# A change to a kernel

A Trainium2 kernel in Tile. Each change is traced through the code before it is run; then its result is given, and at the end why.

## The inputs

From the reference program:

~~~python
kernel_name = 'mk_gnn_resnorm_d1_gnn_r16_466f2a'
~~~

The reference program's inputs, by name, type and shape:

~~~text
x: float32 [3125, 128]
src: int32 [100000]
dst: int32 [100000]
edge_type_5: int32 [100000]
L0_gnn_W_Q: float32 [5, 8, 128, 16]
L0_gnn_W_K: float32 [5, 8, 128, 16]
L0_gnn_W_V: float32 [5, 8, 128, 16]
L0_gnn_attn_bias: float32 [5, 8]
L0_gnn_out_proj_w: float32 [128, 128]
L0_gnn_out_proj_b: float32 [128]
L0_gnn_ln_gamma: float32 [128]
L0_gnn_ln_beta: float32 [128]
~~~

## The kernel

This version passes the check below. Parts that the changes do not touch are left out, as marked.

~~~python
from contextlib import ExitStack
import concourse.bass as bass
import concourse.tile as tile
from concourse import mybir
from concourse._compat import with_exitstack
from concourse.masks import make_identity
F32 = mybir.dt.float32
BF16 = mybir.dt.bfloat16
I32 = mybir.dt.int32
AF = mybir.ActivationFunctionType
ALU = mybir.AluOpType
AX = mybir.AxisListType
PSUM = bass.MemoryType.PSUM
DRAM = bass.MemoryType.DRAM
P = 128
N = 3125
NT = 25
NP = NT * P
R = 5
HEADS = 8
HD = 16
H = 128
E = 100000
C = 782
EP = P * C
NROW = R * NP
QW = H + HEADS
KVW = 2 * H
SW = H + 2 * HEADS
J = 34
NG = C // J
LN_EPS = 1e-5
BIG = 1e30
NEG4 = -4e9
GE = 512
T = GE // P
NGR = -(-E // GE)
HG = 99
HR = NGR - HG
G3 = 3
STEPS = [G3] * ((NGR - 4) // G3) + [2, 2]
NST = len(STEPS)
G0 = [sum(STEPS[:k]) for k in range(NST + 1)]
AT = [(k, i) for k in range(NST) for i in range(STEPS[k])]
WN = 25
WR = WN * R
RH = 3
QN = 8
QR = QN * R
NTILE = -(-E // P)
LANES = R * HEADS
L3 = G3 * LANES
SEG = 64
WIDE = GE + 2 * SEG
MW = WIDE + 1
PADS = GE - SEG - (E - (NGR - 1) * GE) + (2 * HG - NGR) * (GE - SEG)
PW = H + HEADS
FAR = 4000
AHEAD = 3
KVB = 6
KVA = 3
SHUT = -(2.0 ** 126)
# ... lines 63 to 79 left out
):
    nc = tc.nc
    flag = ctx.enter_context(tc.tile_pool(name="flag", bufs=1))
    n_bad_i = flag.tile([1, 1], I32, name="n_bad_i")
# ... lines 84 to 89 left out
    with tc.If(n_bad > 0):
        general_path(
            tc, x, src, dst, edge_type, w_q, w_k, w_v, attn_bias, out_w, out_b, gamma, beta, out
        )
assert G0[-1] == NGR
def slack(b):
    n = min(P * b, N)
    e = E * n / N
    return int(5.0 * max(e * (1 - e / E), 0.0) ** 0.5) + 16 if 0 < n < N else 0
def full_at(b):
    last = P * E // N * (b + 1) + slack(b + 1)
    return -(-min(E, last) // GE) - 1 if b < NT - 1 else NGR - 1
def block_of(g):
    return min(
        b for b in range(NT)
        if b == NT - 1 or P * E // N * (b + 1) - slack(b + 1) >= min(E, (g + 1) * GE)
    )
def windowed_path(
    tc, n_bad_i, x, src, dst, edge_type, w_q, w_k, w_v, attn_bias, out_w, out_b, gamma, beta, out
):
    nc = tc.nc
    ctx = ExitStack()
    const = ctx.enter_context(tc.tile_pool(name="const", bufs=1))
    dram = ctx.enter_context(tc.tile_pool(name="dram", bufs=1, space=DRAM))
    kv_d = dram.tile([((NT - 1) * P + 64) * R, KVW], F32, name="kv_d")
    q_d = dram.tile([NP * R * 3, H], BF16, name="q_d")
    key_d = dram.tile([NGR, GE], BF16, name="key_d")
    msk_d = dram.tile([NGR, MW], BF16, name="msk_d")
    def keep(name, shape, dt=F32):
        return const.tile(shape, dt, name=name)
    idx = keep("idx", [P, T, NGR], I32)
    nkey = keep("nkey", [P, T, NGR])
    over = keep("over", [P, NGR, R])
# ... lines 123 to 132 left out
    def kv_tile(i):
        pool = ctx.enter_context(tc.tile_pool(name=f"kvp{i}", bufs=1))
        return pool.tile([P, T * G3, KVW], F32, name=f"kv{i}")
    early = [kv_tile(i) for i in range(KVA)]
    pre = ExitStack()
    load = pre.enter_context(tc.tile_pool(name="load", bufs=1))
    pps = pre.enter_context(tc.tile_pool(name="pps", bufs=1, space=PSUM))
    work = pre.enter_context(tc.tile_pool(name="work", bufs=2))
# ... lines 141 to 143 left out
    xn = keep("xn", [P, NT, H])
    nc.vector.memset(xn[:, NT - 1, :], 0.0)
    fr = load.tile([1, NGR * T], I32, name="fr")
    nc.vector.memset(fr[:, NTILE:], 0)
    wn = load.tile([2 * R * HEADS, H * HD], F32, name="wn")
    wnq = load.tile([R * HEADS, H * HD], F32, name="wnq")
    def load_x(c0, c1):
        nc.sync.dma_start(
            xn[:, c0:c1, :], x[c0 * P : c1 * P].rearrange("(i p) h -> p i h", p=P)
        )
# ... lines 154 to 168 left out
    def load_rows(name, a, pad):
        t = load.tile([HG, 2, GE], I32, name=name)
        nc.vector.memset(t[:, 1, :], pad)
        nc.sync.dma_start(t[:, 0, :], a[: HG * GE].rearrange("(g i) -> g i", i=GE))
        nc.sync.dma_start(
            t[: HR - 1, 1, :], a[HG * GE : (NGR - 1) * GE].rearrange("(g i) -> g i", i=GE)
        )
        rest = E - (NGR - 1) * GE
        nc.gpsimd.dma_start(
            t[HR - 1 : HR, 1, :rest], a[(NGR - 1) * GE :].rearrange("(g i) -> g i", g=1)
        )
        return t
    mid = SEG + 1
    dst_w = load.tile([HG, 2, mid + GE + SEG], I32, name="dst_w")
    nc.vector.memset(dst_w[:, 1, :], FAR)
    nc.vector.memset(dst_w[:, 0, :mid], -1)
    def rows_of(first, n):
        return bass.AP(
            tensor=dst.tensor, offset=dst.offset + first * GE - mid, ap=[[GE, n], [1, mid + GE + SEG]]
        )
# ... lines 189 to 193 left out
    rest = E - (NGR - 1) * GE
# ... lines 195 to 205 left out
    lr = load.tile([1, NGR], I32, name="lr")
# ... lines 207 to 212 left out
    base = load.tile([HG, 2], I32, name="base")
    def iota(name, pattern, n, base=0, mult=0, dt=F32, pool=const):
        t = pool.tile([P, n], dt, name=name)
        nc.gpsimd.iota(
            t, pattern=pattern, base=base, channel_multiplier=mult,
            allow_small_or_imprecise_dtypes=True,
        )
        return t
# ... lines 221 to 234 left out
    lo = load.tile([1, NGR], F32, name="lo")
    hi = load.tile([1, NGR], F32, name="hi")
# ... lines 237 to 244 left out
    def turn(b):
        tp = pps.tile([P, P], F32, name="tp", tag="tr", bufs=2)
        nc.tensor.transpose(tp, xn[:, b, :], ident)
        xT = work.tile([P, P], F32, name="xT", bufs=6)
        (nc.scalar.copy if b in (1, 3) else nc.vector.tensor_copy)(xT, tp)
        return xT
    xT = {b: turn(b) for b in range(4)}
    wkv = load.tile([P, R, 2, H], F32, name="wkv")
    kv_to = wkv.rearrange("h r s (k d) -> h s r k d", d=HD)
    q_to = wq.rearrange("h r (k d) -> h r k d", d=HD)
    for n, d0 in enumerate(range(0, HD, 4)):
        wp = pps.tile([P, 4, 2, R, HEADS], F32, name="wp", tag="pr", bufs=4)
# ... lines 257 to 265 left out
    def query_weights(d0):
        wp = pps.tile([P, 8, R, HEADS], F32, name="wpq", tag="wp", bufs=2)
        for d in range(8):
            nc.tensor.transpose(
                wp[:, d].rearrange("h r k -> h (r k)"), wnq[:, d0 + d :: HD],
                ident[: R * HEADS, : R * HEADS],
            )
        nc.scalar.copy(q_to[:, :, :, d0 : d0 + 8], wp.rearrange("h d r k -> h r k d"))
    frf = load.tile([1, NGR], F32, name="frf")
    gap = load.tile([P, NGR], F32, name="gap")
    def begins():
        nc.vector.tensor_copy(frf, fr[:, ::T])
        nc.vector.tensor_copy(first, fr[:, ::T])
        nc.vector.tensor_scalar_mul(first15, fr, float(R * 3))
        fp = pps.tile([P, NGR], F32, name="fp", tag="tr", bufs=2)
        nc.tensor.matmul(fp, ones[0:1, :], frf, start=True, stop=True)
        firsts = load.tile([P, NGR], F32, name="firsts")
        nc.vector.tensor_copy(firsts, fp)
        nc.vector.memset(gap[:, 0:1], 0.0)
        nc.vector.tensor_tensor(
            gap[:, 1:], firsts[:, 1:], firsts[:, : NGR - 1], op=ALU.subtract
        )
    def spills():
        nc.vector.scalar_tensor_tensor(
            gap[:, 1:], gap[:, 1:], float(R), nkey[:, T - 1, : NGR - 1],
            op0=ALU.mult, op1=ALU.add,
        )
        nc.vector.tensor_tensor(
            over,
            gap[:, :, None].to_broadcast([P, NGR, R]),
            nrel[:, None, :].to_broadcast([P, NGR, R]),
            op=ALU.is_equal,
        )
    row_in = keep("row_in", [P, 1])
    gather_heads = keep("gather_heads", [P, G3, HEADS])
    def lanes():
        third = load.tile([P, 2], I32, name="third")
# ... lines 303 to 315 left out
    def table(b, xT):
        n_ = P if b < NT - 1 else 64
        kvs = work.tile([P, R * 2, H], F32, name="kvs", bufs=3)
        wf = wkv.rearrange("h r s c -> h (r s) c")
        for n, (c0, c1) in enumerate(((0, 4), (4, 8), (8, 10))):
            pr = pps.tile([P, 4, H], F32, name="pr", tag="pr", bufs=4)
# ... lines 322 to 332 left out
    kvrow = load.tile([HG, 2, GE], F32, name="kvrow")
    keyr = load.tile([HG, 2, GE], F32, name="keyr")
    near = load.tile([HG, 2, T], F32, name="near")
    typr = load.tile([HG, 2, GE], F32, name="typr")
    def keys_a():
        nc.vector.tensor_copy(base, dst_r[:, :, 0])
        basef = load.tile([HG, 2], F32, name="basef")
        nc.vector.tensor_copy(basef, base)
        for s in range(2):
            nc.vector.tensor_scalar(
                keyr[:, s, :], dst_r[:, s, :], basef[:, s : s + 1], float(R),
                op0=ALU.subtract, op1=ALU.mult,
            )
        nc.vector.tensor_copy(near, keyr[:, :, ::P])
    def to_rows(rows, t):
        nc.scalar.dma_start(rows[:HG, :], t[:, 0])
        for p0, p1 in ((0, HR - 1), (HR - 1, HR)):
            nc.scalar.dma_start(rows[HG + p0 : HG + p1, :], t[p0:p1, 1])
    def keys_b():
        nc.vector.tensor_tensor(keyr, keyr, typ_r, op=ALU.add)
        keyb = load.tile([HG, 2, GE], BF16, name="keyb")
        nc.vector.tensor_tensor(
            keyb.rearrange("g s (t i) -> g (s t) i", i=P),
            keyr.rearrange("g s (t i) -> g (s t) i", i=P),
            near.rearrange("g s t -> g (s t)")[:, :, None].to_broadcast([HG, 2 * T, P]),
            op=ALU.subtract,
        )
        to_rows(key_d, keyb)
    def keys_c():
        nc.vector.scalar_tensor_tensor(
            kvrow.rearrange("g s i -> g (s i)"), src_r.rearrange("g s i -> g (s i)"), float(R),
            typ_r.rearrange("g s i -> g (s i)"), op0=ALU.mult, op1=ALU.add,
        )
        nc.scalar.copy(typr, typ_r)
    msk = load.tile([HG, 2, MW], BF16, name="msk")
    def masks_a():
        nc.vector.memset(msk[:, :, WIDE:], -BIG)
        nc.vector.tensor_tensor(
            msk[:, :, :WIDE], dst_w[:, :, :WIDE], dst_w[:, :, 1 : WIDE + 1], op=ALU.not_equal
        )
    def masks_b():
        nc.vector.tensor_scalar_mul(msk[:, :, :WIDE], msk[:, :, :WIDE], -BIG)
        to_rows(msk_d, msk)
    def along(a, s, put):
        ep = pps.tile([P, T, HG], F32, name="ep", tag="wp", bufs=2)
        for t in range(T):
            nc.tensor.transpose(ep[:, t, :], a[:, s, t * P : (t + 1) * P], ident[:HG, :HG])
        n = HR if s else HG
        put(ep[:, :, :n], slice(s * HG, s * HG + n), n)
    def put_idx(ep, g, n):
        nc.vector.tensor_copy(idx[:, :, g], ep)
    def put_key(ep, g, n):
        nc.scalar.mul(nkey[:, :, g], ep, -1.0)
    def turn_types(s):
        ep = pps.tile([P, T, HG], F32, name="ep", tag="wp", bufs=2)
        for t in range(T):
            nc.tensor.transpose(ep[:, t, :], typr[:, s, t * P : (t + 1) * P], ident[:HG, :HG])
        return ep
    def put_typ(ep, s, r):
        done, g0, n = 0, s * HG, HR if s else HG
        while done < n:
            k0 = AT[g0 + done][0]
            i = STEPS[k0]
            m = min(sum(c == i for c in STEPS[k0:]), (n - done) // i)
            nc.vector.tensor_scalar(
                shut[:, k0 : k0 + m, r, : T * i].rearrange("p k (t i) -> p k t i", i=i),
                ep[:, :, done : done + m * i].rearrange("p t (k i) -> p k t i", i=i),
                float(r), SHUT, op0=ALU.not_equal, op1=ALU.mult,
            )
            done += m * i
    def sorted_rows():
        srt = load.tile([HG, 2, GE], BF16, name="srt")
        nc.vector.tensor_tensor(
            srt[:, :, : GE - 1], dst_r[:, :, : GE - 1], dst_r[:, :, 1:], op=ALU.is_gt
        )
        nc.vector.tensor_reduce(vio[:HG, 0:1], srt[:, :, : GE - 1], AX.XY, ALU.add)
    def short_rows():
        lng = load.tile([HG, 2, GE - SEG], BF16, name="lng")
        nc.vector.tensor_tensor(
            lng, dst_r[:, :, : GE - SEG], dst_r[:, :, SEG:], op=ALU.is_equal
        )
        nc.vector.tensor_reduce(vio[:HG, 1:2], lng, AX.XY, ALU.add)
    def sorted_ends():
        lrf = load.tile([1, 2, NGR], F32, name="lrf")
# ... lines 417 to 430 left out
    def short_tiles():
        spans = load.tile([HG, 2, T], F32, name="spans")
# ... lines 433 to 439 left out
        last = load.tile([1, 1], F32, name="last")
# ... lines 441 to 446 left out
    def checks():
        vp = pps.tile([P, 8], F32, name="vp", tag="tr", bufs=2)
        nc.tensor.matmul(vp, ones, vio, start=True, stop=True)
        nc.vector.tensor_reduce(vio[:, 0:1], vp, AX.X, ALU.add)
        nc.vector.tensor_scalar_add(n_bad_i, vio[0:1, 0:1], -float(PADS + 1))
    typ_ep = {}
    def types(s, rs):
        def run():
            if s not in typ_ep:
                typ_ep[s] = turn_types(s)
            for r in rs:
                put_typ(typ_ep[s], s, r)
        return run
# ... lines 460 to 489 left out
    def store_rows(b, q3):
        nc.sync.dma_start(
            q_d[b * P * R * 3 : (b + 1) * P * R * 3, :].rearrange("(p c) h -> p (c h)", c=3 * R),
            q3.rearrange("p r s h -> p (r s h)"),
        )
    first_q = 4
    tps, xts, prs = [], [], []
    for b in range(first_q):
        tp = pps.tile([P, P], F32, name="tp", tag="tr", bufs=2)
        nc.tensor.transpose(tp, xn[:, b, :], ident)
        xt = work.tile([P, P], F32, name="xT", bufs=6)
        nc.scalar.copy(xt, tp)
        q3 = work.tile([P, R, 3, H], BF16, name="q3", bufs=3)
        for c0, c1 in ((0, RH), (RH, R)):
            n_ = c1 - c0
            pr = pps.tile([P, 4, H], F32, name="pr", tag="pr", bufs=4)
            nc.tensor.matmul(pr[:, :n_], xt, wq[:, c0:c1, :], start=True, stop=True)
            nc.scalar.copy(q3[:, c0:c1, 0, :], pr[:, :n_])
            rem = work.tile([P, RH, H], F32, name="rem", bufs=2)
# ... lines 509 to 523 left out
    ow = load.tile([P, H], F32, name="ow")
# ... lines 525 to 532 left out
    op_ = pps.tile([P, P], F32, name="op_", tag="tr", bufs=2)
# ... lines 534 to 536 left out
    ps = ctx.enter_context(tc.tile_pool(name="ps", bufs=1, space=PSUM))
    kvs_ = early + [kv_tile(i) for i in range(KVA, KVB)]
    flow = ctx.enter_context(tc.tile_pool(name="flow", bufs=2))
    live = {}
    def groups(k):
        return range(G0[k], G0[k + 1]) if 0 <= k < NST else ()
    def starts(table, a, b, engine):
        _, at = nc.values_load_multi_w_load_instructions(
            table[0:1, a:b],
            engines=[engine],
            min_val=0,
            max_val=(N - 1) * (R * 3 if table is first15 else 1),
            skip_runtime_bounds_check_because="destinations are nodes",
        )
        return at
    SPE, ACTE = mybir.EngineType.SP, mybir.EngineType.Activation
    def gather(k):
        kv, n = kvs_[k % KVB], len(groups(k))
        for i, g in enumerate(groups(k)):
            for t in range(-(-min(GE, E - g * GE) // P)):
                nc.gpsimd.indirect_dma_start(
                    out=kv[:, t * n + i, :], out_offset=None, in_=kv_d[:, :],
                    in_offset=bass.IndirectOffsetOnAxis(ap=idx[:, t, g : g + 1], axis=0),
                )
    def turn_q(b):
        tp = ps.tile([P, P], F32, name="tp", tag="fin")
        nc.tensor.transpose(tp, xn[:, b, :], ident)
        live["tp", b] = tp
    def turned(b):
        live["xT", b] = xT = flow.tile([P, P], F32, name="xTq", bufs=1)
        nc.scalar.copy(xT, live.pop(("tp", b)))
    def queries(b, c0, c1):
        if c0 == 0:
            live["q3", b] = flow.tile([P, R, 3, H], BF16, name="q3", bufs=1)
        pr = ps.tile([P, c1 - c0, H], F32, name="prq", tag="fin")
        nc.tensor.matmul(pr, live["xT", b], wq[:, c0:c1, :], start=True, stop=True)
        live["pr", b, c0] = pr, live["q3", b][:, c0:c1], c1 - c0
    def first_part(b, c0):
        pr, q3, n = live["pr", b, c0]
        nc.scalar.copy(q3[:, :, 0, :], pr)
    def remainder(b, c0):
        pr, q3, n = live.pop(("pr", b, c0))
        nc.vector.tensor_tensor(pr, pr, q3[:, :, 0, :], op=ALU.subtract)
        live["rem", b, c0] = pr, q3
    def second_part(b, c0):
        rem, q3 = live["rem", b, c0]
        nc.scalar.copy(q3[:, :, 1, :], rem)
    def third_part(b, c0):
        rem, q3 = live.pop(("rem", b, c0))
        nc.vector.tensor_tensor(q3[:, :, 2, :], rem, q3[:, :, 1, :], op=ALU.subtract)
    def store_q(b):
        live.pop(("xT", b))
        store_rows(b, live.pop(("q3", b)))
    def fetch(k):
        gs = groups(k)
        n = len(gs)
        kt = flow.tile([3 * QR, G3, GE], BF16, name="kt", bufs=2)
# ... lines 594 to 597 left out
        qw = flow.tile([3 * QR, T * G3, H], BF16, name="qw", bufs=3)
# ... lines 599 to 602 left out
    def fetch_masks(k):
        n = len(groups(k))
        live["mk", k] = mk = flow.tile([L3, MW], BF16, name="mk", bufs=3)
        rows = msk_d[G0[k] : G0[k] + n]
        nc.sync.dma_start(
            mk[: n * LANES, :],
            bass.AP(tensor=rows.tensor, offset=rows.offset, ap=[[MW, n], [0, LANES], [1, MW]]),
        )
    def spot(k):
        n = len(groups(k))
        hot = flow.tile([3 * QR, G3, GE], BF16, name="hot", bufs=2)
        nc.vector.tensor_scalar(
            hot[:, :n], live.pop(("kt", k))[:, :n], row_in[: 3 * QR], None, op0=ALU.is_equal
        )
        live["hot", k] = hot
    def spread_q(k):
        hot, qw, n = live.pop(("hot", k)), live.pop(("qw", k)), len(groups(k))
        live["qe", k] = qe = ps.tile([P, T * G3, H], F32, name="qe")
        for i in range(n):
            for t in range(T):
                nc.tensor.matmul(
                    qe[:, t * n + i, :], hot[:, i, t * P : (t + 1) * P], qw[:, t * n + i, :],
                    start=True, stop=True,
                )
    def heads(a):
        return a.rearrange("p g (k d) -> p g k d", d=HD)
    def products(k):
        n = T * len(groups(k))
        kv, qe = kvs_[k % KVB], live.pop(("qe", k))
        live["prod", k] = prod = flow.tile([P, T * G3, H], F32, name="prod", bufs=1)
        nc.vector.tensor_tensor(prod[:, :n], kv[:, :n, :H], qe[:, :n], op=ALU.mult)
    def lanes_of(k):
        if ("lx", k) not in live:
            live["lx", k] = flow.tile([P, T * (G3 + 1), R, HEADS], F32, name="lx", bufs=3)
        return live["lx", k]
    def near(a, k, p, i):
        q = slice(p, p + SEG)
        nc.vector.tensor_tensor(
            a,
            live["lg", k][q, i : i + 1, :].to_broadcast([SEG, R, HEADS]),
            shut[q, k, :, i : i + 1].to_broadcast([SEG, R, HEADS]),
            op=ALU.add,
        )
    def logits(k):
        n = len(groups(k))
        lg = ps.tile([P, T * G3 * HEADS], F32, name="lg", tag="small")
        lg = live["lg", k] = lg[:, : T * n * HEADS].rearrange("p (t k) -> p t k", k=HEADS)
        nc.vector.tensor_reduce(lg, heads(live.pop(("prod", k))[:, : T * n]), AX.X, ALU.add)
        if k:
            near(lanes_of(k - 1)[:SEG, len(groups(k - 1)) + 1], k, 0, 0)
        else:
            nc.vector.memset(lanes_of(0)[P - SEG :, (T - 1) * (G3 + 1)], 0.0)
        lx = lanes_of(k)
        nc.vector.tensor_tensor(
            lx.rearrange("p (t j) r k -> p t j r k", t=T)[:, :, 1 : n + 1],
            lg[:, :, None, :].to_broadcast([P, T * n, R, HEADS]).rearrange(
                "p (t i) r k -> p t i r k", t=T
            ),
            shut[:, k, :, : T * n].rearrange("p r n -> p n r")[:, :, :, None].to_broadcast(
                [P, T * n, R, HEADS]
            ).rearrange("p (t i) r k -> p t i r k", t=T),
            op=ALU.add,
        )
        del live["lg", k]
    def pass_on(k):
        n = len(groups(k))
        if k + 1 < NST:
            nc.scalar.copy(
                lanes_of(k + 1)[P - SEG :, (T - 1) * (G3 + 1)],
                live["lx", k][P - SEG :, (T - 1) * (G3 + 1) + n],
            )
        else:
            nc.vector.memset(live["lx", k][:SEG, n + 1], 0.0)
    def turned_lanes(k, c, p, w, j):
        n = len(groups(k))
        nc.tensor.transpose(
            live["lt", k][: n * LANES, c : c + w],
            live["lx", k][p : p + w, j : j + n].rearrange("p g r k -> p (g r k)"),
            ident[p : p + w, p : p + w],
        )
    def turn_logits(k):
        live["lt", k] = ps.tile([L3, 4 * GE // 2], F32, name="lt")
        for t in range(T):
            turned_lanes(k, 2 * SEG + t * P, 0, P, t * (G3 + 1) + 1)
        turned_lanes(k, SEG, P - SEG, SEG, (T - 1) * (G3 + 1))
    def turn_next(k):
        turned_lanes(k, 2 * SEG + GE, 0, SEG, 2)
        del live["lx", k]
    def keep_logits(k):
        n = len(groups(k)) * LANES
        ls = flow.tile([L3, GE], F32, name="ls", bufs=3)
        nc.scalar.copy(ls[:n], live["lt", k][:n, 2 * SEG : 2 * SEG + GE])
        live["ls", k] = ls
    def scans(k):
        n = len(groups(k)) * LANES
        mk, lt = live.pop(("mk", k)), live["lt", k][:n, SEG : SEG + WIDE]
        nc.vector.tensor_tensor_scan(
            lt, mk[:n, :WIDE], lt, -BIG, op0=ALU.add, op1=ALU.max
        )
        nc.vector.tensor_tensor_scan(
            lt[:, ::-1], mk[:n, WIDE:0:-1], lt[:, ::-1], -BIG, op0=ALU.add, op1=ALU.max
        )
    def less_max(k):
        n = len(groups(k)) * LANES
        lt, ls = live.pop(("lt", k)), live["ls", k]
        nc.vector.scalar_tensor_tensor(
            ls[:n], lt[:n, 2 * SEG : 2 * SEG + GE], floor[:n], ls[:n],
            op0=ALU.max, op1=ALU.subtract,
        )
    def exps(k):
        n = len(groups(k)) * LANES
        ls = live["ls", k]
        nc.scalar.activation(ls[:n], ls[:n], AF.Exp, scale=-0.25)
    def turn_exps(k):
        n = len(groups(k))
        ls = live.pop(("ls", k))
        ex = ps.tile([P, T * G3, HEADS], F32, name="ex", tag="small")[:, : T * n]
        for t in range(T):
            nc.tensor.matmul(
                ex[:, t * n : (t + 1) * n], ls[: n * LANES, t * P : (t + 1) * P],
                gather_heads[: n * LANES, :n], start=True, stop=True,
            )
        live["ex", k] = ex
    def weights(k):
        n = T * len(groups(k))
        wv = flow.tile([P, T * G3, PW], F32, name="wv")
        nc.scalar.copy(wv[:, :n, H:], live["ex", k])
        live["wv", k] = wv
    def weigh(k):
        n = T * len(groups(k))
        wv, kv, ex = live["wv", k], kvs_[k % KVB], live.pop(("ex", k))
        nc.vector.tensor_tensor(
            heads(wv[:, :n, :H]), heads(kv[:, :n, H:]),
            ex[:, :, :, None].to_broadcast([P, n, HEADS, HD]), op=ALU.mult,
        )
    def places(g):
        at = flow.tile([P, T, WR], F32, name="at", bufs=5)
        for t in range(T):
            nc.scalar.activation(
                at[:, t, :], row_at[:, :WR], AF.Abs, bias=nkey[:, t, g : g + 1], scale=1.0
            )
        nc.scalar.activation(at, at, AF.Relu, bias=1.0, scale=-1.0)
        live["at", g] = at
    def sums(g):
        k, i = AT[g]
        n = len(groups(k))
        if i == 0:
            live["both", k] = ps.tile([P, G3 * (PW + HEADS)], F32, name="both")
        pp = total(k)[:, i]
        at, wv = live.pop(("at", g)), live["wv", k]
        for t in range(T):
            if g and t == T - 1:
                last, j = AT[g - 1]
                nc.tensor.matmul(
                    pp[:R], over[:, g, :], live["wv", last][:, t * len(groups(last)) + j, :],
                    start=False, stop=False,
                )
            nc.tensor.matmul(
                pp[:WR], at[:, t, :], wv[:, t * n + i, :], start=(t == 0), stop=(t == T - 1)
            )
        if i == 0:
            live.pop(("wv", k - 1), None)
    def total(k):
        return live["both", k][:, : G3 * PW].rearrange("p (g c) -> p g c", g=G3)
    def norm(k):
        n, pp = len(groups(k)), total(k)
        tot = live["both", k][:, G3 * PW :].rearrange("p (g c) -> p g c", g=G3)[:WR, :n]
        nc.vector.tensor_scalar_add(tot, pp[:WR, :n, H:PW], 1e-12)
        den = flow.tile([WR, G3, HEADS], F32, name="den", bufs=1)[:, :n]
        nc.vector.reciprocal(den, tot)
        o5 = flow.tile([WR, G3, H], F32, name="o5")
        nc.vector.tensor_tensor(
            o5[:, :n].rearrange("p g (k d) -> p g k d", d=HD),
            pp[:WR, :n, :H].rearrange("p g (k d) -> p g k d", d=HD),
            den[:, :, :, None].to_broadcast([WR, n, HEADS, HD]),
            op=ALU.mult,
        )
        live["o5", k] = o5
        live.pop(("both", k))
    def relations(k):
        o5 = live.pop(("o5", k))
        live["nodes", k] = nodes = ps.tile([P, G3, WN], F32, name="nodes", tag="fin")
        for i, g in enumerate(groups(k)):
            nc.tensor.matmul(nodes[:, i], o5[:, i], rsum[:WR], start=True, stop=True)
    def by_node(k):
        for i, f in enumerate(starts(first, G0[k], G0[k + 1], ACTE)):
            nc.scalar.copy(oT[:, bass.ds(f, WN)], live["nodes", k][:, i])
    def project(b):
        n = min(P, N - b * P)
        pj = ps.tile([P, H], F32, name="pj", tag="fin")
        nc.tensor.matmul(pj[:n], oT[:, b * P : b * P + n], out_wT, start=True, stop=False)
        nc.tensor.matmul(pj[:n], ones[0:1, :n], lift, start=False, stop=True)
        live["pj", b] = pj
    def pair():
        return flow.tile([P, 2, nc.vector.BN_AGGR_DIM], F32, name="mv", bufs=4)
    def moments(mv, h, n):
        stats = flow.tile([P, nc.vector.BN_STATS_DIM], F32, name="stats")
        nc.vector.bn_stats(stats[:n], h)
        nc.vector.bn_aggr(mv[:n], stats[:n])
    def residual(b):
        n = min(P, N - b * P)
        if ("mv", b) not in live:
            live["mv", b] = pair()
            nc.vector.memset(live["mv", b], 0.0)
        xb = xn[:, b, :]
        nc.vector.tensor_tensor(xb[:n], xb[:n], beta_t[:n], op=ALU.add)
        h = flow.tile([P, H], F32, name="h", bufs=3)
        nc.vector.tensor_tensor(h[:n], live.pop(("pj", b))[:n], xb[:n], op=ALU.add)
        moments(live["mv", b][:, 0, :], h[:n], n)
        live["h", b] = h
    def roots(b):
        sd = flow.tile([P, 2], F32, name="sd")
        nc.scalar.activation(sd, live["mv", b][:, :, 1], AF.Sqrt, bias=eps_t, scale=1.0)
        live["sd", b] = sd
    def norms(b):
        sd, mv = live.pop(("sd", b)), live.pop(("mv", b))
        nc.vector.reciprocal(sd, sd)
        if b < NT:
            n = min(P, N - b * P)
            h = live.pop(("h", b))
            nc.vector.scalar_tensor_tensor(
                h[:n], h[:n], mv[:n, 0, 0:1], gamma_t[:n], op0=ALU.subtract, op1=ALU.mult
            )
            y = flow.tile([P, H], F32, name="y")
            nc.vector.scalar_tensor_tensor(
                y[:n], h[:n], sd[:n, 0:1], xn[:n, b, :], op0=ALU.mult, op1=ALU.add
            )
            if ("mv", b + 1) not in live:
                live["mv", b + 1] = pair()
                nc.vector.memset(live["mv", b + 1], 0.0)
            nxt = live["mv", b + 1]
            moments(nxt[:, 1, :], y[:n], n)
            live["y", b] = y
        if b:
            n = min(P, N - (b - 1) * P)
            z = flow.tile([P, H], F32, name="z")
            nc.vector.tensor_scalar(
                z[:n], live.pop(("y", b - 1))[:n], mv[:n, 1, 0:1], sd[:n, 1:2],
                op0=ALU.subtract, op1=ALU.mult,
            )
            live["z", b - 1] = z
    def store_z(b):
        n = min(P, N - b * P)
        nc.sync.dma_start(out[b * P : b * P + n, :], live.pop(("z", b))[:n, :])
    done_at = {b: min(AT[full_at(b)][0] + 3, NST + 1) for b in range(NT)}
    for b in range(1, NT):
        done_at[b] = max(done_at[b], done_at[b - 1] + 1)
    done_at[NT] = done_at[NT - 1] + 1
    block_at = {k: b for b, k in done_at.items()}
# ... lines 852 to 867 left out
    spot(1)
    def take(k):
        if k + 3 < NST:
            fetch(k + 3)
        if k + 1 < NST:
            fetch_masks(k + 1)
        if block_at.get(k - 2):
            store_z(block_at[k - 2] - 1)
    def finish(k):
        if groups(k):
            norm(k)
            relations(k)
            by_node(k)
    def shares(k):
        scans(k)
        less_max(k)
        exps(k)
    def exped(k):
        turn_exps(k)
        weights(k)
    def lanes_turned(k):
        turn_logits(k)
        keep_logits(k)
    for k in range(NST - 1):
        new, old = k >= 1, bool(groups(k - 2))
        q0 = q_at.get(k)
        q, c0, c1 = (
            (q_at[k - 1], 0, RH) if k - 1 in q_at
            else (q_at[k - 2], RH, R) if k - 2 in q_at else (None, 0, 0)
        )
        done, rooted = block_at.get(k), block_at.get(k - 1)
        sum_g, place_g = list(groups(k - 2)), list(groups(k - 2))[1:]
        def place_next():
            if place_g:
                places(place_g.pop(0))
        def sum_next():
            if sum_g:
                sums(sum_g.pop(0))
# ... lines 906 to 942 left out
        sum_next()
        if done is not None:
            project(done)
        if new:
            shares(k - 1)
        take(k)
        if c0:
            store_q(q)
        if groups(k - 1):
            places(G0[k - 1])
        sum_next()
        if rooted is not None:
            norms(rooted)
        if done is not None:
            residual(done)
            roots(done)
    k = NST - 1
    done, rooted = block_at.get(k), block_at.get(k - 1)
    exped(k - 2)
    lanes_turned(k - 1)
    places(G0[k - 2] + 1)
    products(k)
    finish(k - 3)
    weigh(k - 2)
    logits(k)
    pass_on(k)
    for g in groups(k - 2)[2:]:
        places(g)
    turn_next(k - 1)
    sums(G0[k - 2])
    shares(k - 1)
    take(k)
    lanes_turned(k)
    turn_next(k)
    for g in groups(k - 2)[1:]:
        sums(g)
    shares(k)
    if rooted is not None:
        norms(rooted)
    if done is not None:
        project(done)
        residual(done)
        roots(done)
    k = NST
    done, rooted = block_at.get(k), block_at.get(k - 1)
    take(k)
    for j in (k - 2, k - 1):
        exped(j)
        weigh(j)
        for g in groups(j):
            places(g)
        finish(j - 1)
        for g in groups(j):
            sums(g)
    if done is not None:
        project(done)
        residual(done)
    if rooted is not None:
        norms(rooted)
    finish(k - 1)
    if done is not None:
        roots(done)
    ahead = [b for b in range(NT) if done_at[b] > NST]
    for b in ahead:
        project(b)
        residual(b)
    for k in range(NST + 1, done_at[NT] + 3):
        done, rooted = block_at.get(k), block_at.get(k - 1)
        if rooted is not None:
            norms(rooted)
        if done is not None:
            roots(done)
        if block_at.get(k - 2):
            store_z(block_at[k - 2] - 1)
# ... lines 1017 to 1034 left out
):
    nc = tc.nc
    const = ctx.enter_context(tc.tile_pool(name="const", bufs=1))
    dram = ctx.enter_context(tc.tile_pool(name="dram", bufs=1, space=DRAM))
    ps = ctx.enter_context(tc.tile_pool(name="ps", bufs=1, space=PSUM))
    q_tab = dram.tile([NROW + 1, QW], F32, name="q_tab")
    kv_tab = dram.tile([NROW + 1, KVW], F32, name="kv_tab")
    presorted = dram.tile([EP, 2], I32, name="presorted")
    by_pair = dram.tile([EP, 2], I32, name="by_pair")
    states = dram.tile([EP + 1, SW], F32, name="states")
    edges = ctx.enter_context(tc.tile_pool(name="edges", bufs=1))
    pay = edges.tile([P, C, 2], I32, name="pay")
    pos = edges.tile([P, C], F32, name="pos")
    pos_i = edges.tile([P, C], I32, name="pos_i")
    ones_c = edges.tile([P, C], F32, name="ones_c")
    nc.vector.memset(ones_c, 1.0)
    load_ctx = ExitStack()
    load = load_ctx.enter_context(tc.tile_pool(name="load", bufs=1))
    def load_edges(name, a, pad):
        t = load.tile([P, C], I32, name=name)
        nc.vector.memset(t, pad)
        for p0, p1 in ((0, 112), (112, 127)):
            rows = a[p0 * C : p1 * C]
            nc.sync.dma_start(t[p0:p1, :], rows.rearrange("(p c) -> p c", c=C))
        rest = E - 127 * C
        nc.sync.dma_start(t[127:128, :rest], a[127 * C : E].rearrange("(p c) -> p c", p=1))
        return t
# ... lines 1062 to 1064 left out
    x_t = const.tile([P, NT, H], F32, name="x_t")
# ... lines 1066 to 1069 left out
    ident = const.tile([P, P], F32, name="ident")
    make_identity(nc, ident)
    step_i = const.tile([P, P], I32, name="step_i")
    nc.gpsimd.iota(step_i, pattern=[[1, P]], base=0, channel_multiplier=-1)
    lane = const.tile([P, P], BF16, name="lane")
# ... lines 1075 to 1077 left out
    row0 = const.tile([P, 1], F32, name="row0")
# ... lines 1079 to 1085 left out
    before = const.tile([P, P], F32, name="before")
    nc.vector.tensor_scalar(before, step_i, 0.0, None, op0=ALU.is_gt)
    upto = const.tile([P, P], F32, name="upto")
    nc.vector.tensor_scalar(upto, step_i, 0.0, None, op0=ALU.is_ge)
    ones = const.tile([P, P], F32, name="ones")
    nc.vector.memset(ones, 1.0)
    zeros = const.tile([1, KVW], F32, name="zeros")
# ... lines 1093 to 1102 left out
    def scatter(table, group):
        for j in range(C):
            st = nc.gpsimd.indirect_dma_start(
                out=table[:, :],
                out_offset=bass.IndirectOffsetOnAxis(ap=pos_i[:, j : j + 1], axis=0),
                in_=pay[:, j, :],
                in_offset=None,
            )
            tc.declare_no_dep(st.ins, group=group, reason="every edge has a row of its own")
            tc.add_to_no_dep_group(group, st.ins)
    digit = load.tile([P, C], I32, name="digit")
    here = load.tile([P, C], F32, name="here")
    run = load.tile([P, C], F32, name="run")
    off = load.tile([P, 1], F32, name="off")
    so_far = load.tile([P, 1], F32, name="so_far")
    value = load.tile([P, 1], F32, name="value")
    def rank_by_digit(n_values):
# ... lines 1120 to 1122 left out
        with tc.For_i(0, n_values, 1):
            nc.vector.tensor_scalar(here, digit, value, None, op0=ALU.is_equal)
            nc.vector.tensor_tensor_scan(run, ones_c, here, 0.0, op0=ALU.mult, op1=ALU.add)
            both = ps.tile([P, 2], F32, name="small", tag="small", bufs=2)
# ... lines 1127 to 1142 left out
    gamma_t = const.tile([P, H], F32, name="gamma_t")
    nc.sync.dma_start(gamma_t, gamma.partition_broadcast(P))
    beta_t = const.tile([P, H], F32, name="beta_t")
    nc.sync.dma_start(beta_t, beta.partition_broadcast(P))
    out_b_t = const.tile([P, H], F32, name="out_b_t")
    nc.sync.dma_start(out_b_t, out_b.partition_broadcast(P))
    eps_t = const.tile([P, 1], F32, name="eps_t")
    nc.vector.memset(eps_t, LN_EPS)
    def transposed(in_, name):
        t = ps.tile([P, P], F32, name=name, tag="tr", bufs=2)
        nc.tensor.transpose(t, in_, ident)
        return t
    out_wT = const.tile([P, H], F32, name="out_wT")
    with tc.tile_pool(name="proj", bufs=2) as proj:
        w = proj.tile([P, 3 * R, H], F32, name="w", bufs=1)
# ... lines 1158 to 1163 left out
        bias4 = proj.tile([P, R, HEADS], F32, name="bias4", bufs=1)
        nc.scalar.dma_start(bias4, attn_bias.partition_broadcast(P))
        nc.vector.tensor_scalar_mul(bias4, bias4, 4.0)
        ow = proj.tile([P, H], F32, name="ow", bufs=1)
# ... lines 1168 to 1171 left out
        for i in range(NT):
            xT = proj.tile([P, P], F32, name="xT")
            nc.vector.tensor_copy(xT, transposed(x_t[:, i, :], "xT_ps"))
            qs = proj.tile([P, R, QW], F32, name="qs")
            kvs = proj.tile([P, R, 2, H], F32, name="kvs")
            kvf = kvs.rearrange("p r s h -> p (r s) h")
            for n, (b0, b1) in enumerate(((0, 4), (4, 7), (7, 11), (11, 15))):
                pr = ps.tile([P, 4, H], F32, name="pr", bufs=3)
# ... lines 1180 to 1192 left out
    last_i = const.tile([P, P], I32, name="last_i")
    with tc.tile_pool(name="hist", bufs=2) as hist:
        digit_i = hist.tile([P, 2, C], I32, name="digit_i", bufs=1)
        nc.vector.tensor_scalar(digit_i[:, 0, :], pay[:, :, 1], P - 1, None, op0=ALU.bitwise_and)
        nc.vector.tensor_scalar(digit_i[:, 1, :], pay[:, :, 1], 7, None, op0=ALU.arith_shift_right)
        digits = hist.tile([P, 2, C], BF16, name="digits", bufs=1)
        nc.vector.tensor_copy(digits, digit_i)
        table = ps.tile([P, P], F32, name="table", tag="acc")
        for g in range(NG):
            hot = hist.tile([P, 2, J, P], BF16, name="hot")
# ... lines 1203 to 1217 left out
        n_edges = hist.tile([P, P], F32, name="n_edges", bufs=1)
        nc.vector.tensor_copy(n_edges, table)
        ends = ps.tile([P, 2, P], F32, name="ends", tag="acc")
        nc.tensor.matmul(ends[:, 0, :], upto, n_edges, start=True, stop=True)
        nc.tensor.matmul(ends[:, 1, :], ones, n_edges, start=True, stop=True)
        first = hist.tile([P, P + 1], F32, name="first", bufs=1)
# ... lines 1224 to 1228 left out
        last = hist.tile([P, P], F32, name="last", bufs=1)
        nc.vector.tensor_tensor(last, first[:, :P], ends[:, 0, :], op=ALU.add)
        nc.vector.scalar_tensor_tensor(last, n_edges, 0.0, last, op0=ALU.is_gt, op1=ALU.mult)
        nc.vector.tensor_scalar_add(last_i, last, float(EP))
    idx = edges.tile([P, C, 2], I32, name="idx")
    nc.sync.dma_start(idx, by_pair.rearrange("(p c) w -> p c w", c=C))
    reset = edges.tile([P, C], F32, name="reset")
# ... lines 1236 to 1238 left out
    trail = const.tile([P, SW], F32, name="trail")
    state_rows = states[:EP].rearrange("(p c) w -> p c w", c=C)
    with tc.tile_pool(name="flow", bufs=2) as flow:
        old = None
        for g in range(NG):
            j0 = g * J
            q = flow.tile([P, J, QW], F32, name="q")
            kv = flow.tile([P, J, KVW], F32, name="kv")
# ... lines 1247 to 1256 left out
            st = flow.tile([P, J, SW], F32, name="st")
# ... lines 1258 to 1261 left out
            lg = flow.tile([P, J, HEADS], F32, name="lg")
# ... lines 1263 to 1276 left out
            ex = flow.tile([P, 2, J, HEADS], F32, name="ex")
# ... lines 1278 to 1314 left out
    with tc.tile_pool(name="carry", bufs=1) as carry:
        key0 = carry.tile([P, 1], F32, name="key0")
        nc.vector.tensor_copy(key0, idx[:, 0, 1:2])
        key1 = carry.tile([P, 1], F32, name="key1")
        nc.vector.tensor_copy(key1, idx[:, C - 1, 1:2])
        same = carry.tile([P, P], F32, name="same")
# ... lines 1321 to 1328 left out
        shut = carry.tile([P, P], F32, name="shut")
# ... lines 1330 to 1333 left out
        wide = carry.tile([P, HEADS, P], F32, name="wide")
# ... lines 1335 to 1337 left out
        cm = carry.tile([P, HEADS], F32, name="cm")
        nc.vector.tensor_reduce(cm, wide, AX.X, ALU.max)
        part = carry.tile([P, HEADS, P], F32, name="part")
# ... lines 1341 to 1345 left out
        nc.scalar.activation(part, part, AF.Exp, scale=-0.25)
# ... lines 1347 to 1349 left out
        came = ps.tile([P, H + HEADS], F32, name="came", tag="acc")
# ... lines 1351 to 1355 left out
        lead = carry.tile([P, C], F32, name="lead")
        nc.vector.tensor_scalar(lead, idx[:, :, 1], key0, None, op0=ALU.is_equal)
        end = carry.tile([P, 1], F32, name="end")
        nc.vector.tensor_reduce(end, lead, AX.X, ALU.add)
        end_i = carry.tile([P, 1], I32, name="end_i")
        nc.vector.tensor_tensor(end_i, end, row0, op=ALU.add)
        got = carry.tile([P, SW], F32, name="got")
# ... lines 1363 to 1368 left out
        new = carry.tile([P, SW], F32, name="new")
        nm = new[:, H + HEADS :]
        nc.vector.tensor_tensor(nm, got[:, H + HEADS :], cm, op=ALU.max)
        f = carry.tile([P, 2, HEADS], F32, name="f")
        nc.vector.tensor_tensor(f[:, 0, :], got[:, H + HEADS :], nm, op=ALU.subtract)
        nc.vector.tensor_tensor(f[:, 1, :], cm, nm, op=ALU.subtract)
        nc.scalar.activation(f, f, AF.Exp, scale=0.25)
        add = carry.tile([P, H + HEADS], F32, name="add")
# ... lines 1377 to 1393 left out
    with tc.tile_pool(name="node", bufs=3) as node:
        def normed(y, h):
            stats = node.tile([P, nc.vector.BN_STATS_DIM], F32, name="stats")
            nc.vector.bn_stats(stats, h)
            mv = node.tile([P, nc.vector.BN_AGGR_DIM], F32, name="mv")
            nc.vector.bn_aggr(mv, stats)
            sd = node.tile([P, 1], F32, name="sd")
            nc.scalar.activation(sd, mv[:, 1:2], AF.Sqrt, bias=eps_t, scale=1.0)
            nc.vector.reciprocal(sd, sd)
            nc.vector.tensor_scalar(y, h, mv[:, 0:1], sd, op0=ALU.subtract, op1=ALU.mult)
        for i in range(NT):
            sg = node.tile([P, R, SW], F32, name="sg")
# ... lines 1406 to 1413 left out
            den = node.tile([P, R, HEADS], F32, name="den")
            nc.vector.tensor_scalar_add(den, sg[:, :, H : H + HEADS], 1e-12)
            nc.vector.reciprocal(den, den)
            o5 = node.tile([P, R, HEADS, HD], F32, name="o5")
# ... lines 1418 to 1424 left out
            o = node.tile([P, H], F32, name="o")
            nc.vector.tensor_reduce(o, o5.rearrange("p r k d -> p (k d) r"), AX.X, ALU.add)
            oT = node.tile([P, P], F32, name="oT")
            nc.scalar.copy(oT, transposed(o, "o_ps"))
            pj = ps.tile([P, H], F32, name="pj", tag="pr", bufs=3)
            nc.tensor.matmul(pj, oT, out_wT, start=True, stop=True)
            h = node.tile([P, H], F32, name="h")
            nc.vector.tensor_tensor(h, pj, out_b_t, op=ALU.add)
            nc.vector.tensor_tensor(h, h, x_t[:, i, :], op=ALU.add)
            y = node.tile([P, H], F32, name="y")
# ... lines 1435 to 1438 left out
            z = node.tile([P, H], F32, name="z")
# ... lines 1440 to 1442 left out
_INS = [
# ... lines 1444 to 1456 left out
def kernel(**inputs):
# ... lines 1458 to 1462 left out
    for name in _INS:
        a = np.ascontiguousarray(inputs[name])
        arrays[f"in_{name}"] = a
        args.append(
            nc.dram_tensor(f"in_{name}", a.shape, mybir.dt.from_np(a.dtype), kind="ExternalInput").ap()
        )
    args.append(nc.dram_tensor("out_0", (N, H), F32, kind="ExternalOutput").ap())
# ... lines 1470 to 1474 left out
~~~

## The check

Each version is built for the chip and then run in the instruction-level simulator with its race detector on. The run must end, and the outputs must be finite and agree with the reference within bounds. A version can fail by a data race, a semaphore race, a deadlock, NaN or inf, wrong values, a read of memory that it has not written, or a refusal by the build. The simulator fills memory that was never written with NaN and refuses most reads of bytes that still belong to an earlier tile. Tile gives a tile its slot at its first write; tiles of one tag take their slots in the order in which the code first writes them, while other ready work may be reordered; a deadlock over slots is found when the kernel is built. The race detector takes semaphore waits and drains, with what follows from them, as order. Queue order serves between TensorE's matmuls and transposes, except in the row-tile case below; on another engine it does not order a compute instruction's write after an earlier compute instruction's read, whatever the distance. It also counts as data races, when nothing orders them, two engines on one PSUM bank and 32-partition quadrant, reads included; two matmuls from different row tiles of one tiling mode into one bank and quadrant; and two Pool instructions in which different Q7 cores both read or both write the same 16 partitions, the cores being counted from each operand's start partition. A wait on an engine's compute instruction covers its earlier compute instructions. Most reads of SBUF or PSUM bytes last written under another tensor's name are refused, padding included.

## Change 1, to the kernel above

~~~diff
--- before.py
+++ after.py
@@ -99,6 +99,8 @@
 def full_at(b):
     last = P * E // N * (b + 1) + slack(b + 1)
     return -(-min(E, last) // GE) - 1 if b < NT - 1 else NGR - 1
+def tiles_of(g):
+    return -(-min(GE, E - g * GE) // P)
 def block_of(g):
     return min(
         b for b in range(NT)
@@ -553,7 +555,7 @@
     def gather(k):
         kv, n = kvs_[k % KVB], len(groups(k))
         for i, g in enumerate(groups(k)):
-            for t in range(-(-min(GE, E - g * GE) // P)):
+            for t in range(tiles_of(g)):
                 nc.gpsimd.indirect_dma_start(
                     out=kv[:, t * n + i, :], out_offset=None, in_=kv_d[:, :],
                     in_offset=bass.IndirectOffsetOnAxis(ap=idx[:, t, g : g + 1], axis=0),
@@ -680,8 +682,8 @@
             live["lx", k][p : p + w, j : j + n].rearrange("p g r k -> p (g r k)"),
             ident[p : p + w, p : p + w],
         )
-    def turn_logits(k):
-        live["lt", k] = ps.tile([L3, 4 * GE // 2], F32, name="lt")
+    def turn_logits(k, room=None):
+        live["lt", k] = ps.tile([L3, 4 * GE // 2], F32, name="lt") if room is None else room
         for t in range(T):
             turned_lanes(k, 2 * SEG + t * P, 0, P, t * (G3 + 1) + 1)
         turned_lanes(k, SEG, P - SEG, SEG, (T - 1) * (G3 + 1))
@@ -737,28 +739,31 @@
         )
     def places(g):
         at = flow.tile([P, T, WR], F32, name="at", bufs=5)
-        for t in range(T):
+        n = tiles_of(g)
+        for t in range(n):
             nc.scalar.activation(
                 at[:, t, :], row_at[:, :WR], AF.Abs, bias=nkey[:, t, g : g + 1], scale=1.0
             )
-        nc.scalar.activation(at, at, AF.Relu, bias=1.0, scale=-1.0)
+        nc.scalar.activation(at[:, :n], at[:, :n], AF.Relu, bias=1.0, scale=-1.0)
         live["at", g] = at
     def sums(g):
         k, i = AT[g]
         n = len(groups(k))
-        if i == 0:
+        if i == 0 and ("both", k) not in live:
             live["both", k] = ps.tile([P, G3 * (PW + HEADS)], F32, name="both")
         pp = total(k)[:, i]
         at, wv = live.pop(("at", g)), live["wv", k]
-        for t in range(T):
-            if g and t == T - 1:
+        end = tiles_of(g) - 1
+        for t in range(end + 1):
+            if g and t == end:
                 last, j = AT[g - 1]
                 nc.tensor.matmul(
-                    pp[:R], over[:, g, :], live["wv", last][:, t * len(groups(last)) + j, :],
+                    pp[:R], over[:, g, :],
+                    live["wv", last][:, (T - 1) * len(groups(last)) + j, :],
                     start=False, stop=False,
                 )
             nc.tensor.matmul(
-                pp[:WR], at[:, t, :], wv[:, t * n + i, :], start=(t == 0), stop=(t == T - 1)
+                pp[:WR], at[:, t, :], wv[:, t * n + i, :], start=(t == 0), stop=(t == end)
             )
         if i == 0:
             live.pop(("wv", k - 1), None)
@@ -787,9 +792,9 @@
     def by_node(k):
         for i, f in enumerate(starts(first, G0[k], G0[k + 1], ACTE)):
             nc.scalar.copy(oT[:, bass.ds(f, WN)], live["nodes", k][:, i])
-    def project(b):
+    def project(b, tag="fin"):
         n = min(P, N - b * P)
-        pj = ps.tile([P, H], F32, name="pj", tag="fin")
+        pj = ps.tile([P, H], F32, name="pj", tag=tag)
         nc.tensor.matmul(pj[:n], oT[:, b * P : b * P + n], out_wT, start=True, stop=False)
         nc.tensor.matmul(pj[:n], ones[0:1, :n], lift, start=False, stop=True)
         live["pj", b] = pj
@@ -799,13 +804,16 @@
         stats = flow.tile([P, nc.vector.BN_STATS_DIM], F32, name="stats")
         nc.vector.bn_stats(stats[:n], h)
         nc.vector.bn_aggr(mv[:n], stats[:n])
-    def residual(b):
+    def shifted(b):
         n = min(P, N - b * P)
         if ("mv", b) not in live:
             live["mv", b] = pair()
             nc.vector.memset(live["mv", b], 0.0)
         xb = xn[:, b, :]
         nc.vector.tensor_tensor(xb[:n], xb[:n], beta_t[:n], op=ALU.add)
+    def residual(b):
+        n = min(P, N - b * P)
+        xb = xn[:, b, :]
         h = flow.tile([P, H], F32, name="h", bufs=3)
         nc.vector.tensor_tensor(h[:n], live.pop(("pj", b))[:n], xb[:n], op=ALU.add)
         moments(live["mv", b][:, 0, :], h[:n], n)
@@ -954,66 +962,79 @@
         if rooted is not None:
             norms(rooted)
         if done is not None:
+            shifted(done)
             residual(done)
             roots(done)
     k = NST - 1
-    done, rooted = block_at.get(k), block_at.get(k - 1)
-    exped(k - 2)
+    o = k - 2
+    rest = [b for b in range(NT) if done_at[b] >= k]
+    begun = rest[0] - 1
+    assert done_at[begun] == k - 1 and rest == [NT - 2, NT - 1]
+    assert full_at(rest[0]) < G0[k] and len(groups(k)) == 2
+    exped(o)
     lanes_turned(k - 1)
-    places(G0[k - 2] + 1)
+    places(G0[o] + 1)
     products(k)
-    finish(k - 3)
-    weigh(k - 2)
     logits(k)
+    weigh(o)
+    turn_next(k - 1)
     pass_on(k)
-    for g in groups(k - 2)[2:]:
-        places(g)
-    turn_next(k - 1)
-    sums(G0[k - 2])
-    shares(k - 1)
-    take(k)
-    lanes_turned(k)
+    room = ps.tile([P, T * G3, H], F32, name="qe").rearrange("p n h -> p (n h)")
+    turn_logits(k, room[:L3, : 2 * GE])
     turn_next(k)
-    for g in groups(k - 2)[1:]:
-        sums(g)
-    shares(k)
-    if rooted is not None:
-        norms(rooted)
-    if done is not None:
-        project(done)
-        residual(done)
-        roots(done)
-    k = NST
-    done, rooted = block_at.get(k), block_at.get(k - 1)
-    take(k)
-    for j in (k - 2, k - 1):
-        exped(j)
-        weigh(j)
-        for g in groups(j):
-            places(g)
-        finish(j - 1)
-        for g in groups(j):
-            sums(g)
-    if done is not None:
-        project(done)
-        residual(done)
-    if rooted is not None:
-        norms(rooted)
-    finish(k - 1)
-    if done is not None:
-        roots(done)
-    ahead = [b for b in range(NT) if done_at[b] > NST]
-    for b in ahead:
-        project(b)
-        residual(b)
-    for k in range(NST + 1, done_at[NT] + 3):
-        done, rooted = block_at.get(k), block_at.get(k - 1)
-        if rooted is not None:
-            norms(rooted)
-        if done is not None:
-            roots(done)
-        if block_at.get(k - 2):
-            store_z(block_at[k - 2] - 1)
+    scans(k - 1)
+    norm(o - 1)
+    relations(o - 1)
+    by_node(o - 1)
+    sums(G0[o])
+    keep_logits(k)
+    places(G0[o] + 2)
+    less_max(k - 1)
+    exps(k - 1)
+    scans(k)
+    less_max(k)
+    exps(k)
+    sums(G0[o] + 1)
+    places(G0[k - 1])
+    exped(k - 1)
+    weigh(k - 1)
+    sums(G0[o] + 2)
+    places(G0[k - 1] + 1)
+    exped(k)
+    weigh(k)
+    live["both", k - 1] = room[:, 2 * GE : 2 * GE + G3 * (PW + HEADS)]
+    sums(G0[k - 1])
+    places(G0[k])
+    norm(o)
+    relations(o)
+    by_node(o)
+    sums(G0[k - 1] + 1)
+    places(G0[k] + 1)
+    norms(begun)
+    for b in rest:
+        shifted(b)
+    norm(k - 1)
+    sums(G0[k])
+    relations(k - 1)
+    by_node(k - 1)
+    sums(G0[k] + 1)
+    project(rest[0], "small")
+    store_z(begun - 1)
+    norm(k)
+    relations(k)
+    by_node(k)
+    residual(rest[0])
+    roots(rest[0])
+    project(rest[1])
+    norms(rest[0])
+    store_z(rest[0] - 1)
+    residual(rest[1])
+    roots(rest[1])
+    norms(rest[1])
+    store_z(rest[0])
+    roots(NT)
+    norms(NT)
+    store_z(rest[1])
     ctx.close()
 @with_exitstack
 def general_path(
~~~

### Trace

1. The diff, hunk by hunk.
 - `tiles_of(g)`: helper, also used in `gather`.
 - `turn_logits(k, room=None)`: `lt` may lie in a given PSUM view.
 - `places`/`sums`: loops stop at `tiles_of(g)`; `both` may already be in `live`.
 - `project(b, tag)`: `pj` on tag `fin` or `small`.
 - `residual` is split into `shifted` (mv pair, beta add) and `residual`.
 - The tail for k = 65 is rewritten: a `qe` tile `room` holds `lt` of step 65 and `both` of step 64. Tags touched include `qe`, `lt`, `small`, `fin`, `both`, `wv`, `at`, `mv`.

2. Constants. NGR = ceil(100000/512) = 196, STEPS = 64 threes and two twos, NST = 66. So o = 63 has groups 189 to 191, step 64 has 192 and 193, step 65 has 194 and 195. `tiles_of(195)` = ceil(160/128) = 2; every other group gives 4, and `gather` is unchanged.

3. Do the asserts hold? For b = 23, last = 98304 + 204 + 16 = 98524, so `full_at` = 192, step 64, done_at = 67. For b = 24, min gives 67, raised to 68; done_at[25] = 69. For b = 22, last = 94208 + 385 = 94593, `full_at` = 184, step 61, done_at = 64. For b = 21, 90112 + 487 = 90599, group 176, step 58, done_at = 61. Hence `begun` = 22, `rest` = [23, 24], 192 < 194, and all asserts hold.

4. Does removing `take(65)` and `take(66)` lose a store or a fetch? Fetches for k + 3 and masks for k + 1 = 66 are out of range; masks 65 come from `take(64)`. `take(65)` stored `block_at[63] - 1`, but 63 has no block. `take(66)` stored 21, now `store_z(begun - 1)`. Blocks 22, 23 and 24 are stored by `store_z(rest[0] - 1)`, `store_z(rest[0])` and `store_z(rest[1])`. z20 went out in `take(63)`. Every block is stored once.

5. Short loop in `places`/`sums`. For g = 195, Abs and Relu write `at[:, :2]`, and the matmuls read t = 0 and 1 only. At t = 0, start=True; at t = 1 the `over` matmul runs first with start=False, then the stop matmul. Its index is `(T - 1) * 2 + 0` = 6 of wv65, the last tile of group 194, as the old index gave. The dropped tiles hold padding edges only (160 = 128 + 32 real rows). For other groups end = 3, identical to before. No unwritten `at` byte is read.

6. Space and banks. `room` is [128, 1536] fp32, three banks under `qe`, a name that already sets the tag. `room[:120, :1024]` fills banks 0 and 1; `2 * GE` = 1024 starts bank 2, where 432 columns end at 1456. Totals: qe 3, lt 2, small 1, fin 1, both 1, eight banks, no growth; `pj` in `small` is 512 B in a one-bank slot. The PSUM page of the Trainium skill says that a start matmul clears bits over the whole bank on the quadrants it writes; bank 2 holds only `both` of step 64, whose groups are done one after another, so nothing open is cleared.

7. Who writes lt 65? Transposes fill columns 128 to 640, 64 to 128 and, by `turn_next(65)`, 640 to 704. `scans` reads 64 to 704. `pass_on(65)` zeroes column n + 1 = 3 of lx65 before `turn_next(65)` reads columns 2 and 3. `turn_next(64)` needs column 3 of lx64, which `near` in `logits(65)` writes earlier. `keep_logits(65)` copies before `scans(65)` overwrites. The `qe` slot frees at `products(65)`, traced before `room` is first written.

8. Suspicion: `logits(k)` now precedes `weigh(o)`. lg65 wants the single `small` slot that ex63 holds, and the last reader of ex63 is `weigh(63)`, later in the code. Does it lock? `weigh(63)` needs wv63, kv and ex63, all independent of lg65. First writes within a tag are held in code order; `weigh(63)` is ready and may go first, after which the slot frees. No cycle exists.

9. Suspicion: `exped(k)` writes wv65 before `sums(G0[k - 1])`, and `wv` has two buffers. wv65 takes the slot of wv63, and `sums(192)` still reads wv63 through `over`. The writer of wv65 therefore waits for `sums(192)`. That needs at192 (from `places(G0[k - 1])`), wv64 (from `weigh(64)`) and bank 2 of `room`; none comes from wv65. wv64 itself needs wv62, last read by `sums(189)`, traced earlier. ex65 needs only `weigh(64)` finished. So the chain is sums(192), wv65, weigh(65), then pj23 in `small`: acyclic.

10. Remaining slots. `at` has five buffers: at189 to at193 fill them; at194 waits for `sums(189)` and at195 for `sums(190)`, both earlier. `both`: both62 frees at `norm(62)`, both63 at `norm(o)`, then both65 at `sums(194)`. `fin`: pj22, nodes 62 to 65, pj24, each read before the next is traced. `small`: lg65, ex64, ex65, pj23. `o5` has two buffers, and each is consumed by `relations` in turn.

11. Data order of the ends. `project(23)` follows `by_node(64)`, which covers group 192; the later `by_node(65)` write to oT is a tracked write after read. mv23 is created in `norms(22)`, mv24 in `shifted(24)`, mv25 in `norms(24)`; four buffers suffice. `roots(24)` reads slot 1 of mv24, written by `norms(23)` just before; `roots(23)` reads slot 1 of mv23 from `norms(22)`. `shifted` adds beta once per block, before `residual` and before `norms` reads xn. For block 24, 53 rows are used and the memset covers the rest of mv.

12. Lines 906 to 942 of the loop are left out; the visible tail requires of them only lx, qe, sums of step 62 and both62, as the old tail did.

13. Forecast. No fault stands. The riskiest new access is the wv65 write over wv63, closed by the release of wv63, which awaits `sums(192)`, itself free of wv65; second is lg65 over ex63, closed the same way by `weigh(63)`. The residual risk is a slot lock at build, for which no cycle was found.

Verdict before the run: it passes the check (chance of passing: 80 in 100).

### Result

The version deadlocked.

~~~text
DeadlockException: Deadlock detected!
Tile lg_13184 (needed by I-13185, InstTensorReduce from kernel.py::652) is waiting for a slot of tag 'small' of pool 'ps' (bufs=1); all of that tag's slots are held by ex_13161.
If the tiles on a line above must be live at the same time, raise bufs= for their tag or give some of them another tag.
  line 1491, in kernel: with tile.TileContext(nc) as tc:
~~~

## Trying a fix

The message has lg_13184, first written by reduce I-13185, waiting for the one `small` slot held by ex_13161. Counting back over `products(k)`, `places`, `lanes_turned(k - 1)` and `exped(o)` makes them lg65 and ex63, the pair that step 8 cleared. The change put `logits(k)` before `weigh(o)`, the last reader of ex63. Both are VectorE work, and the build did not bring the later reader forward past the blocked write. The last use must therefore be traced before the next first write: `weigh(o)` goes ahead of `logits(k)`. The same slip stands at wv65: `exped(k)` writes it before `sums(G0[k - 1])` reads wv63 through `over`, with two `wv` buffers, so that sum moves up too.

~~~diff
--- before.py
+++ after.py
@@ -976,6 +976,6 @@
     places(G0[o] + 1)
     products(k)
+    weigh(o)
     logits(k)
-    weigh(o)
     turn_next(k - 1)
     pass_on(k)
@@ -1001,8 +1001,8 @@
     sums(G0[o] + 2)
     places(G0[k - 1] + 1)
+    live["both", k - 1] = room[:, 2 * GE : 2 * GE + G3 * (PW + HEADS)]
+    sums(G0[k - 1])
     exped(k)
     weigh(k)
-    live["both", k - 1] = room[:, 2 * GE : 2 * GE + G3 * (PW + HEADS)]
-    sums(G0[k - 1])
     places(G0[k])
     norm(o)
~~~

Every reader of ex63 is now traced before lg65, and every reader of wv63 before wv65. `weigh(o)` needs only ex63, wv63 and gathered rows; `sums(192)` needs at192, wv64, wv63 and bank 2 of `room`, all prepared earlier. No tile or bank is added. The remaining risk is a fault hidden behind the build stop, such as in the shared `room` or the short last group; the recounted slots of `at`, `fin`, `both` and `mv` show none. Chance of passing: 85 in 100.

The patched version passed the check.

The run confirms that this order builds and passes; the patched version was not run on a chip. The first hunk cures the fault and gives up only `logits(k)` ahead of `weigh(o)`. The second puts the step 65 `exped` behind `sums(G0[k - 1])` and was not tested alone. "The same slip stands at wv65" is unproven: that wait joins ScalarE and TensorE, not one engine.

## Why change 1 failed

The rule comes from the build's message: with one `small` slot, the next tile of the tag gets it only after the last use of the tile that holds it. The passing kernel protected this with `weigh(k - 2)` before `logits(k)`. No data dependency between the two is printed; that a blocked first write holds back later work of its own engine is the likely mechanism, which the message does not state.

On a chip. The build stops while the instructions are being ordered, so no program exists and nothing reaches a chip.

The trace in hindsight. Step 8 found the exact pair and closed it wrongly: "`weigh(63)` is ready and may go first, after which the slot frees." It assumed that the build would place a later VectorE instruction ahead of one waiting for a slot. The printed code showed the danger: tag `small` has `bufs=1`, `lg` and `ex` share it, and the diff moves the holder's last reader behind the new first write.

Step 9 rests on a like assumption, but across two engines, and it is unproved rather than shown false. `wv65` waits for `sums(192)`, which the change also traces later, though it runs on TensorE while the waiting copy runs on ScalarE. The patched version moved that sum up together with the first repair, so no run shows whether that wait alone would lock, and "acyclic" was not established. Step 13 repeats both closures.

Step 12's "only" is too narrow: `exped(o)` also takes `ls` of step 63 and `sums(G0[o])` reads `wv` of step 62, both made in the loop over earlier steps, though neither is the fault here. The arithmetic of steps 2 to 4 holds on recounting.

To carry over. When a change reorders calls whose tiles share a tag, check whether every last reader of the tile whose slot the new tile takes is written before the new tile's first write. If that reader comes later on the same engine and `tc.manual_schedule` fixes that engine's order, do not count on reordering to free the slot.
